# A change to a kernel

A Trainium2 kernel in raw Bass. Each change is traced through the code before it is run; then its result is given, and at the end why.

## The inputs

The reference program's inputs, by name, type and shape:

~~~text
L0_attn_x: float32 [16, 512, 128]
L0_attn_gate_w: float32 [8, 128]
L0_attn_q_w: float32 [128, 128]
L0_attn_k_w: float32 [8, 128, 128]
L0_attn_v_w: float32 [8, 128, 128]
L0_attn_fmq1_w: float32 [16, 16]
L0_attn_fmq2_w: float32 [16, 16]
L0_attn_fmk1_w: float32 [16, 16]
L0_attn_fmk2_w: float32 [16, 16]
L0_attn_norm_w: float32 [16]
L0_attn_o_w: float32 [128, 128]
L0_ffn_lin0_w: float32 [128, 128]
L0_ffn_lin0_b: float32 [128]
L0_ffn_swi1_w1: float32 [128, 128]
L0_ffn_swi1_b1: float32 [128]
L0_ffn_swi1_w2: float32 [128, 128]
L0_ffn_swi1_b2: float32 [128]
L0_ffn_gate_w: float32 [8, 128]
L0_ffn_exp_w1: float32 [8, 128, 128]
L0_ffn_exp_w3: float32 [8, 128, 128]
L0_ffn_exp_w2: float32 [8, 128, 128]
L0_ffn_sh_w1: float32 [128, 256]
L0_ffn_sh_w3: float32 [128, 256]
L0_ffn_sh_w2: float32 [256, 128]
L0_ffn_lin1_w: float32 [128, 128]
L0_ffn_lin1_b: float32 [128]
L0_ffn_swi2_w1: float32 [128, 128]
L0_ffn_swi2_b1: float32 [128]
L0_ffn_swi2_w2: float32 [128, 128]
L0_ffn_swi2_b2: float32 [128]
L0_c: float32 [16, 128]
L0_wmod: float32 [128, 768]
~~~

## The kernel

This version passes the check below. Parts that the changes do not touch are left out, as marked.

~~~python
from contextlib import ExitStack
import concourse.bass as bass
from concourse import mybir
ALU = mybir.AluOpType
ACT = mybir.ActivationFunctionType
AX = mybir.AxisListType
F32 = mybir.dt.float32
F32R = mybir.dt.float32r
BF16 = mybir.dt.bfloat16
U32 = mybir.dt.uint32
I32 = mybir.dt.int32
P = 128
D = 128
NB = 16
S = 512
NT = S // P
TILES = NB * NT
E = 8
TOPA = 2
# ... lines 20 to 26 left out
BLOCKS = tuple(-(-(NT * TOPA * n + E - 1) // 4) * 4 for n in SUPER)
NS = len(SUPER)
# ... lines 29 to 42 left out
def adaln_block(nc, x, gate_wT, q_w, k_w, v_wT, fmT, norm_c, o_wT, lin0, lin0_b, s1w1, s1b1, s1w2, s1b2, fgateT,
                ew1, ew3, ew2, shw1, shw3, shw2, lin1, lin1_b, s2w1, s2b1, s2w2, s2b2, cT, wmod, out):
    ctx = ExitStack()
    with ctx:
# ... lines 47 to 54 left out
        wide = ctx.enter_context(nc.psum_tensor("wide", [P, 4, 512], F32))
# ... lines 56 to 73 left out
        wslot = sb("wslot", [P, TILES, TOPA])
        idxs = sb("idxs", [P, TILES, TOPA], U32)
# ... lines 76 to 90 left out
        gst = kept("gst", [P, 2, NT * TOPA, D])
# ... lines 92 to 108 left out
        tw = [gst[:, i // 2, 4 * (i % 2):4 * (i % 2) + 4, :].rearrange("p a (t e) -> p (a t) e", e=E) for i in range(4)]
# ... lines 110 to 120 left out
        before = wq[:, :, :, :].rearrange("p b e i -> p (b e i)")[:, 0:E * E].rearrange("p (e f) -> p e f", e=E)
        sel127 = logit[:, :, :].rearrange("p t e -> p (t e)")
        slot, first, ends = (wfull[:, :, :].rearrange("q b t -> q (b t)")[:, NBK * i:NBK * i + NBK] for i in range(3))
        which = kept("which", [P, NBK])
# ... lines 125 to 195 left out
        s_ws = sem("slot_weights_ready")
# ... lines 197 to 206 left out
        s_scat = [sem(f"rows_scattered{s}") for s in range(NS)]
        def scatter(pool, t, k):
            s = sum(t >= NT * b for b in B0[1:])
            pool.indirect_dma_start(hs[s], bass.IndirectOffsetOnAxis(idxs[:, t, k:k + 1], 0), hq[:, t, :], None,
                                    bounds_check=BLOCKS[s] * P - 1, oob_is_err=False).then_inc(s_scat[s], 16)
# ... lines 212 to 217 left out
        def norm_stats(dve, link, mean, stats, var, t):
            link(dve.tensor_tensor(mean, stats[:, :, 1], stats[:, :, 4], ALU.add))
            link(dve.tensor_scalar(mean, mean, 0.5, None, ALU.mult))
            link(dve.tensor_tensor(t, stats[:, :, 1], stats[:, :, 4], ALU.subtract))
# ... lines 222 to 233 left out
        def tiles_of(lo, hi):
            return slice(NT * lo, NT * hi)
# ... lines 236 to 239 left out
        def chained(dve, ins):
            count[0] += 1
            ins.then_inc(s_ch, 1)
# ... lines 243 to 291 left out
        def table(dve, s, part):
            nb, nk = SUPER[s], BLOCKS[s]
            cs = slice(C0[s], C0[s + 1])
            if part < 6:
                half, step = divmod(part, 3)
                hs_ = slice(C0[s] + half * HALF, C0[s] + (half + 1) * HALF)
# ... lines 298 to 306 left out
                else:
                    chained(dve, dve.tensor_reduce(ends[:, hs_], within[:, :, :], AX.X, ALU.max))
                    if half:
# ... lines 310 to 315 left out
            elif part == 7:
                chained(dve, dve.tensor_scalar(which[:, cs], which[:, cs], float(KV), None, ALU.mult))
                chained(dve, dve.tensor_copy(expert[:, cs], which[:, cs]))
                chained(dve, dve.tensor_tensor(gap[:, cs], ends[:, cs], slot[:, cs], ALU.subtract))
            elif part == 8:
                chained(dve, dve.tensor_tensor(endrel[:, cs], ends[:, cs], first[:, cs], ALU.subtract))
# ... lines 322 to 324 left out
            else:
                ps = bank[3][:, 3 * P:3 * P + nk] if s else bank[2][:, 0:nk]
                dve.wait_ge(s_last, s + 1)
                chained(dve, dve.tensor_tensor(erel[:, C0[s] + 1:C0[s + 1]], ps[:, 0:nk - 1],
                                               first[:, C0[s] + 1:C0[s + 1]], ALU.subtract))
# ... lines 330 to 332 left out
        def slot_weights(dve, s0, s1, part):
# ... lines 334 to 336 left out
            else:
                chained(dve, dve.tensor_tensor(prod, (one, two)[part - 1], t, ALU.mult))
                chained(dve, dve.tensor_reduce(wslot[:, tiles_of(B0[s0], B0[s1]), part - 1], prod, AX.X, ALU.add))
                if part == 2:
                    dve.sem_inc(s_ws, 1)
# ... lines 342 to 355 left out
        with nc.Block() as block:
# ... lines 357 to 391 left out
            def _(pool):
                made = [0]
                def link(ins):
                    made[0] += 1
                    ins.then_inc(s_mask, 1)
# ... lines 397 to 434 left out
                for n, (w, parts) in enumerate(((w1s, w1p), (w3s, w3p), (w2s, w2p))):
                    pool.wait_ge(s_wh, n + 1)
                    pool.tensor_tensor(parts[:, 1, :, :], w[:, :, :], parts[:, 0, :, :],
                                       ALU.subtract).then_inc(s_wl, 1)
# ... lines 439 to 442 left out
                for t in range(NT * SUPER[0]):
                    if t % 3 == 0:
                        pool.wait_ge(s_qb, 9 + t // 3)
                    for k in range(TOPA):
                        scatter(pool, t, k)
            @block.scalar
            def _(act):
# ... lines 450 to 452 left out
                act.activation(q1T[:, :], bank[6][:, 0:P], ACT.Copy).then_inc(s_wcopy, 1)
                act.activation(q2T[:, :], bank[6][:, P:2 * P], ACT.Copy).then_inc(s_wcopy, 1)
                for e in range(E):
                    act.wait_ge(s_fold, 2 + e)
                    act.activation(kvv[:, e, 0:P], bank[e % 4][:, 0:P], ACT.Copy)
                    act.activation(kvv[:, e, 2 * P:3 * P], bank[e % 4][:, P:2 * P], ACT.Copy).then_inc(s_wcopy, 1)
                def deviation(n, lo, hi):
                    act.wait_ge(s_var, n)
                    tiles = tiles_of(lo, hi)
# ... lines 462 to 468 left out
                def step(i, u, at):
                    if at < NB:
                        act.wait_ge(s_xT, i + 1)
                        act.activation(hT[:, u, :], bank[0][:, :], ACT.Identity, bias=mods[:, 0, bass.ds(i, 1)],
                                       scale=mods[:, 1, bass.ds(i, 1)]).then_inc(s_hT, 1)
                    if at:
                        act.wait_ge(s_hb, i)
                        act.activation(hq[:, bass.ds((i - 1) * NT, NT), 0:D],
                                       bank[6][:, :].rearrange("p (i d) -> p i d", d=D), ACT.Copy).then_inc(s_hqh, 1)
                    if at < NB:
                        act.wait_ge(s_qp, i + 1)
                        past(act, s_qf, i - 1)
                        act.activation(q1s[:, u, :], bank[2 + 2 * u][:, :], ACT.Copy).then_inc(s_q1, 1)
                    if at:
                        act.wait_ge(s_qb, i)
                        act.activation(hq[:, bass.ds((i - 1) * NT, NT), D:ROW],
                                       bank[7][:, :].rearrange("p (i d) -> p i d", d=D), ACT.Copy).then_inc(s_hqq, 1)
                def split_weights():
                    act.wait_ge(s_w1, 16 * NW1)
                    for w, parts in ((w1s, w1p), (w3s, w3p), (w2s, w2p)):
                        act.activation(parts[:, 0, :, :], w[:, :, :], ACT.Copy).then_inc(s_wh, 1)
# ... lines 490 to 501 left out
                act.activation(linT[:, :, :], bank[3][:, 0:2 * P].rearrange("p (a c) -> p a c", c=P),
                               ACT.Copy).then_inc(s_lc, 1)
                act.wait_ge(s_lp, 1)
                for n, m in enumerate((1, 2, 4, 5)):
                    act.activation(mat[:, m, :], bank[3][:, n * P:(n + 1) * P], ACT.Copy)
                    ins = act.activation(bias[:, m:m + 1], wide[:, 0, n:n + 1], ACT.Identity, bias=bias[:, m:m + 1])
                ins.then_inc(s_lin, 1)
# ... lines 509 to 595 left out
            def _(dve):
                def link(ins):
                    chained(dve, ins)
# ... lines 599 to 604 left out
                def norm_of(n, lo, hi):
                    tiles = tiles_of(lo, hi)
# ... lines 607 to 622 left out
                for f in range(4):
                    ins = dve.tensor_tensor(fm[:, f, :], fm[:, f, :], headm[:, :], ALU.mult)
                ins.then_inc(s_bd, 1)
# ... lines 626 to 633 left out
                def normalise(b, u):
                    past(dve, s_xT, b - 1)
                    for k in range(NT):
                        t = b * NT + k
                        ins = dve.tensor_scalar(xh[:, u, k, :], x_all[:, t, :], mean[:, bass.ds(t, 1)],
                                                rstd[:, bass.ds(t, 1)], ALU.subtract, ALU.mult)
                    ins.then_inc(s_xh, 1)
# ... lines 641 to 657 left out
                def choose_second(s):
# ... lines 659 to 664 left out
                    link(dve.tensor_tensor(t, pos, m.unsqueeze(2).to_broadcast([P, NT * SUPER[s], E]), ALU.subtract))
# ... lines 666 to 705 left out
                        choice_weights(1)
                    elif i == COUNT + 8:
                        table(dve, 0, 7)
                        table(dve, 0, 8)
                        for part in range(3):
                            slot_weights(dve, 0, 1, part)
                choose_second(NS - 1)
                table(dve, 0, 9)
                choice_weights(2)
                choice_weights(3)
                for par in range(2):
                    link(dve.tensor_reduce(parity[:, par:par + 1],
                                           headm[:, :].rearrange("p (h r) -> p h r", r=2 * DK)[:, :, par * DK],
                                           AX.X, ALU.add))
                link(dve.tensor_scalar(oT[:, :], oT[:, :], normc[:, 0:1], None, ALU.mult))
                dve.wait_ge(s_cnt, NS)
                keep_counts(dve, 1, NS, wide[:, 1:NS, :])
        ph.close()
        h_all = hq[:, :, D:ROW]
        s_os = [sem("attended_stored0"), sem("attended_stored1")]
        s_g = [sem("rows_gathered0"), sem("rows_gathered1")]
        s_gw = sem("rows_weighted")
        s_gs = sem("rows_summed")
        s_gq = sem("sums_squared")
        s_cc = sem("combine_chain")
        s_on = sem("heads_normalised")
        s_onT = sem("heads_turned")
        s_onc = sem("heads_copied")
        s_y = sem("projected")
        s_yc = sem("gated")
        s_yT = sem("gated_turned")
        s_x2 = sem("residual_added")
        s_ne = sem("norm_statistics")
        s_nv = sem("norm_variance")
        s_nc = sem("deviation_chain")
        s_no = sem("norm_offset")
        s_fx = sem("ff_normalised")
        s_fT = sem("ff_turned")
        s_fh = sem("ff_modulated")
        s_w1 = sem("ff_gate_product")
        s_sg = sem("ff_gate")
        s_w2 = sem("ff_up_product")
        s_h2 = sem("ff_hidden")
        s_rl = sem("router_products")
        s_rlc = sem("router_copied")
        s_rk = sem("router_chain")
        s_x1 = sem("router_exponent")
        s_wt = sem("weights_turned")
        s_wc = sem("weights_copied")
        s_cw = sem("weights_spread")
        PERIOD, GATHER, CHAIN, ROUTE = 10, 19, 10, 33
        J1 = [C0[1] + 46 + PERIOD * b for b in range(NB)]
        assert all(J1[B0[s]] - GATHER >= C0[s + 1] + 3 for s in range(NS))
        def at(step, slot, batches=NB):
            b, rest = divmod(slot - step - J1[0], PERIOD)
            return b if rest == 0 and 0 <= b < batches else None
        def group(step, slot):
            b = at(step + 16, slot)
            return b // 4 if b is not None and b % 4 == 3 else None
        def halves_of(b):
            return gst[:, b % 2, :, :].rearrange("p (i s) d -> p i s d", s=TOPA)
        def post_pool(pool, slot):
            for k in range(NT * TOPA):
                b = at(k - GATHER, slot)
                if b is not None:
                    u, s = b % 2, sum(b >= x for x in B0[1:])
                    if k == 0:
                        for i in range(2):
                            pool.wait_ge(s_os[i], 16 * ((C0[s + 1] // 2 + 1 - i) // 2))
                        if b >= 2:
                            pool.wait_ge(s_onT, b - 1)
                    t = b * NT + k // TOPA
                    pool.indirect_dma_start(gst[:, u, k, :], None, orow[s],
                                            bass.IndirectOffsetOnAxis(idxs[:, t, k % TOPA:k % TOPA + 1], 0),
                                            bounds_check=BLOCKS[s] * P - 1, oob_is_err=False).then_inc(s_g[u], 16)
        def post_act(act, slot):
            for half in range(2):
                b = at(half - 11, slot)
                if b is not None:
                    act.wait_ge(s_g[b % 2], 16 * NT * TOPA * (b // 2 + 1))
                    act.wait_ge(s_ws, 2)
                    for k in range(4 * half, 4 * half + 4):
                        ins = act.activation(gst[:, b % 2, k, :], gst[:, b % 2, k, :], ACT.Copy,
                                             scale=wslot[:, b * NT + k // TOPA, k % TOPA:k % TOPA + 1])
                    ins.then_inc(s_gw, 1)
            b = at(-8, slot)
            if b is not None:
                act.wait_ge(s_gs, b + 1)
                act.activation(halves_of(b)[:, :, 1, :], halves_of(b)[:, :, 0, :], ACT.Square).then_inc(s_gq, 1)
            b = at(0, slot)
            if b is not None:
                act.wait_ge(s_onT, b + 1)
                act.activation(jt[:, :], bank[3][:, :], ACT.Copy).then_inc(s_onc, 1)
            b = at(1, slot)
            if b is not None:
                act.wait_ge(s_y, b + 1)
                act.activation(jm[:, :], bank[3][:, :], ACT.Copy, scale=mods[:, 2, b:b + 1]).then_inc(s_yc, 1)
            b = at(8, slot)
            if b is not None:
                act.wait_ge(s_no, b + 1)
                if b:
                    act.wait_ge(s_h2, b)
                for i in range(NT):
                    ins = act.activation(js[:, i * D:(i + 1) * D], x_all[:, b * NT + i, :], ACT.Identity,
                                         bias=offset[:, i:i + 1], scale=inv[:, NT * H + i:NT * H + i + 1])
                ins.then_inc(s_fx, 1)
            b = at(9, slot)
            if b is not None:
                act.wait_ge(s_fT, b + 1)
                act.activation(jh[:, :], bank[3][:, :], ACT.Identity, bias=mods[:, 3, b:b + 1],
                               scale=mods[:, 4, b:b + 1]).then_inc(s_fh, 1)
            b = at(13, slot)
            if b is not None:
                act.wait_ge(s_w1, b + 1)
                act.activation(js[:, :], bank[3][:, :], ACT.Silu, bias=bias[:, 1:2]).then_inc(s_sg, 1)
            r = group(2, slot)
            if r is not None:
                act.wait_ge(s_rk, ROUTE * r + 2)
                act.activation(ex[:, :, :], ex[:, :, :], ACT.Exp).then_inc(s_x1, 1)
            r = group(12, slot)
            if r is not None:
                act.wait_ge(s_wt, r + 1)
                if r:
                    act.wait_ge(s_cw, 16 * r)
                act.activation(wrow[:, :, :], bank[3][0:E * NT, :].rearrange("q (b t) -> q b t", t=P),
                               ACT.Copy).then_inc(s_wc, 1)
        def post_pe(pe, slot):
            def turn_job(src):
                for i in range(NT):
                    mm = pe.transpose(bank[3][:, i * P:(i + 1) * P], src[:, i, :], ident[:, :])
                return mm
            def by_tile(src):
                return src[:, :].rearrange("p (i d) -> p i d", d=D)
            def product(w, src):
                return pe.matmul(bank[3][:, :], w, src, start=True, stop=True)
            b = at(0, slot)
            if b is not None:
                pe.wait_ge(s_on, b + 1)
                if b:
                    pe.wait_ge(s_fh, b)
                turn_job(halves_of(b)[:, :, 1, :]).then_inc(s_onT, 1)
            b = at(1, slot)
            if b is not None:
                pe.wait_ge(s_onc, b + 1)
                product(oT[:, :], jt[:, :]).then_inc(s_y, 1)
            b = at(2, slot)
            if b is not None:
                pe.wait_ge(s_yc, b + 1)
                turn_job(by_tile(jm)).then_inc(s_yT, 1)
            b = at(9, slot)
            if b is not None:
                pe.wait_ge(s_fx, b + 1)
                pe.wait_ge(s_x2, b + 1)
                if b:
                    pe.wait_ge(s_rlc, b)
                if b >= 5 and b % 4 == 1:
                    pe.wait_ge(s_wc, (b - 5) // 4 + 1)
                turn_job(by_tile(js)).then_inc(s_fT, 1)
            b = at(13, slot)
            if b is not None:
                pe.wait_ge(s_fh, b + 1)
                if b + 1 < NB:
                    pe.wait_ge(s_x2, b + 2)
                product(mat[:, 1, :], jh[:, :]).then_inc(s_w1, 1)
            b = at(14, slot)
            if b is not None:
                pe.wait_ge(s_sg, b + 1)
                product(mat[:, 2, :], jh[:, :]).then_inc(s_w2, 1)
            b = at(15, slot)
            if b is not None:
                pe.wait_ge(s_h2, b + 1)
                for i in range(NT):
                    mm = pe.matmul(bank[3][:, i * E:(i + 1) * E], h_all[:, b * NT + i, :], gF[:, :],
                                   start=True, stop=True)
                mm.then_inc(s_rl, 1)
            r = group(12, slot)
            if r is not None:
                pe.wait_ge(s_rk, ROUTE * (r + 1))
# ... lines 884 to 888 left out
        def post_freed(dve, slot):
            b = at(2, slot)
            if b is not None:
# ... lines 892 to 895 left out
            if b is not None:
# ... lines 897 to 902 left out
            if b is not None:
# ... lines 904 to 907 left out
        def post_dve(dve, slot):
            def invert(b, lo, hi):
                r = slice(0 if b < NB else NT * H, NV if b else NT * H)
                y, v, t = inv[:, r], var[:, r], tmp[:, r]
                def link(n, ins):
                    ins.then_inc(s_nc, 1)
                    dve.wait_ge(s_nc, CHAIN * b + n)
                for n in range(lo, hi):
                    if n == 1:
                        link(n, dve.tensor_scalar(y.bitcast(I32), v.bitcast(I32), -0.5, float(0x5f3759df), ALU.mult,
                                                  ALU.add))
                    elif n % 3 == 2:
                        link(n, dve.tensor_tensor(t, y, y, ALU.mult))
                    elif n % 3 == 0:
                        link(n, dve.scalar_tensor_tensor(out=t, in0=t, scalar=-0.5, in1=v, op0=ALU.mult,
                                                         op1=ALU.mult))
                    else:
                        link(n, dve.scalar_tensor_tensor(out=y, in0=t, scalar=1.5, in1=y, op0=ALU.add,
                                                         op1=ALU.mult))
            def route(r, part):
                logits = logit[:, :, :]
                m = top[:, :]
                mb = m.unsqueeze(2).to_broadcast([P, RT, E])
                def link(n, ins):
                    ins.then_inc(s_rk, 1)
                    dve.wait_ge(s_rk, ROUTE * r + n)
                if part == 1:
                    link(1, dve.tensor_reduce(m, logits, AX.X, ALU.max))
                    link(2, dve.tensor_tensor(ex[:, :, :], logits, mb, ALU.subtract))
                elif part < 10:
                    k, later = divmod(part - 2, 2)
                    src = logits if k == 0 else left[:, :, :]
                    n = 2 + 7 * k
                    if not later:
                        link(n + 1, dve.tensor_reduce(m, src, AX.X, ALU.max))
                        link(n + 2, dve.tensor_tensor(equal[:, :, :], src, mb, ALU.is_equal))
                        link(n + 3, dve.tensor_tensor(equal[:, :, :], equal[:, :, :],
                                                      eslot[:, :].unsqueeze(1).to_broadcast([P, RT, E]), ALU.mult))
                        link(n + 4, dve.tensor_reduce(m, equal[:, :, :], AX.X, ALU.max))
                    else:
                        link(n + 5, dve.tensor_tensor(one[:, :, :], equal[:, :, :], mb, ALU.is_equal))
                        if k == 0:
                            link(n + 6, dve.tensor_copy(picked[:, :, :], one[:, :, :]))
                        else:
                            link(n + 6, dve.tensor_tensor(picked[:, :, :], picked[:, :, :], one[:, :, :], ALU.add))
                        if k < TOPF - 1:
                            link(n + 7, dve.scalar_tensor_tensor(out=left[:, :, :], in0=one[:, :, :], scalar=LOW,
                                                                 in1=src, op0=ALU.mult, op1=ALU.add))
                elif part == 10:
                    dve.wait_ge(s_x1, r + 1)
                    link(30, dve.tensor_tensor(ex[:, :, :], ex[:, :, :], picked[:, :, :], ALU.mult))
                    link(31, dve.tensor_reduce(m, ex[:, :, :], AX.X, ALU.add))
                else:
                    link(32, dve.reciprocal(m, m))
                    if r:
                        dve.wait_ge(s_wt, r)
                    link(33, dve.tensor_tensor(wq[:, :, :, :].rearrange("p b e i -> p b i e"),
                                               ex[:, :, :].rearrange("p (b i) e -> p b i e", i=NT),
                                               m.rearrange("p (b i) -> p b i", i=NT).unsqueeze(3)
                                               .to_broadcast([P, 4, NT, E]), ALU.mult))
            b = at(-9, slot)
            if b is not None:
                dve.wait_ge(s_gw, 2 * b + 2)
                gv = halves_of(b)
                dve.tensor_tensor(gv[:, :, 0, :], gv[:, :, 0, :], gv[:, :, 1, :], ALU.add).then_inc(s_gs, 1)
            b = at(-7, slot)
            if b is not None:
                v = var[:, 0:NT * H]
                dve.wait_ge(s_gq, b + 1)
                dve.tensor_reduce(v.rearrange("p (i h) -> p i h", h=H),
                                  halves_of(b)[:, :, 1, :].rearrange("p i (h d) -> p i h d", d=DK), AX.X,
                                  ALU.add).then_inc(s_cc, 1)
                dve.wait_ge(s_cc, 2 * b + 1)
                dve.tensor_scalar(v, v, 1.0 / DK, EPS, ALU.mult, ALU.add).then_inc(s_cc, 1)
                dve.wait_ge(s_cc, 2 * b + 2)
            b = at(3, slot)
            if b is not None:
                dve.wait_ge(s_x2, b + 1)
                for i in range(NT):
                    ins = dve.bn_stats(bst[:, i, :], x_all[:, b * NT + i, :])
                ins.then_inc(s_ne, 1)
            b = at(4, slot)
            if b is not None:
                dve.wait_ge(s_ne, 2 * b + 1)
                for i in range(NT):
                    ins = dve.bn_aggr(mv[:, i, :], bst[:, i, :])
                ins.then_inc(s_ne, 1)
                dve.wait_ge(s_ne, 2 * b + 2)
                dve.tensor_scalar(var[:, NT * H:NV], mv[:, :, 1], EPS, None, ALU.add).then_inc(s_nv, 1)
                dve.wait_ge(s_nv, b + 1)
            for step, ops in ((-5, (1, 4)), (-4, (4, 8)), (-3, (8, CHAIN + 1))):
                b = at(step, slot, NB + 1)
                if b is not None:
                    invert(b, *ops)
                    if step == -3 and b:
                        dve.scalar_tensor_tensor(out=offset[:, :], in0=mv[:, :, 0], scalar=-1.0,
                                                 in1=inv[:, NT * H:NV], op0=ALU.mult,
                                                 op1=ALU.mult).then_inc(s_no, 1)
            b = at(-2, slot)
            if b is not None:
                gv = halves_of(b)
                r = inv[:, 0:NT * H].rearrange("p (i h) -> p i h", h=H)
                dve.tensor_tensor(gv[:, :, 1, :].rearrange("p i (h d) -> p i h d", d=DK),
                                  gv[:, :, 0, :].rearrange("p i (h d) -> p i h d", d=DK),
                                  r.unsqueeze(3).to_broadcast([P, NT, H, DK]), ALU.mult).then_inc(s_on, 1)
            for part in range(1, 12):
                r = group(part, slot)
                if r is not None:
                    route(r, part)
        def store_weights(sp, r):
            sp.wait_ge(s_wc, r + 1)
            sp.dma_start(cw[4 * r:4 * r + 4].rearrange("b q t -> q b t"), wrow[:, :, :]).then_inc(s_cw, 16)
        s_cb = [sem("weight_rows_loaded0"), sem("weight_rows_loaded1")]
        def rows_of(u, lo, hi):
            return hq[:, (u * E + lo) * NT:(u * E + hi) * NT, 0:D]
        def load_weights(sp, b):
            if b % 4 == 0:
                sp.wait_ge(s_cw, 16 * (b // 4 + 1))
            sp.dma_start(rows_of(b % 2, 0, E),
                         cw[b].unsqueeze(0).to_broadcast([P, E * NT, P])).then_inc(s_cb[b % 2], 16)
        ph = ExitStack()
        def tb(name, shape, dt=F32):
            return ph.enter_context(nc.sbuf_tensor(name, shape, dt))
        rows = tb("rows", [P, 3, 2, ROW])
        turned = tb("turned", [P, 3, 2, 2, P])
        k1s = tb("k1s", [P, 2, P])
        kx = tb("kx", [P, 2, 2, 2 * P])
        vx = tb("vx", [P, 6, H, 2 * DK])
        att = tb("att", [P, 2, 4, 2 * P])
        sh = tb("sh", [P, 2, P])
        kf, km, qm, sm = (hq[:, 4 * i:4 * i + 4, 0:D] for i in range(4))
        assert NT * B0[1] >= 16
        oTs = tb("oTs", [P, 2 * P])
        ob = tb("ob", [P, 2, 2, D])
        s_ld = [sem(f"rows_loaded{i}") for i in range(3)]
        s_t = sem("rows_turned")
        s_te = sem("turned_copied")
        s_kv = sem("k_v_products")
        s_ve = sem("k1_v_copied")
        s_vz = sem("zeros_between")
        s_kf = sem("k_features")
        s_km = sem("k_features_masked")
        s_kt = sem("k_turned")
        s_kx = sem("k_heads_split")
        s_qm = sem("q_masked")
        s_s = sem("scores_ready")
        s_a = sem("scores_masked")
        s_st = sem("states_ready")
        s_sh = sem("states_masked")
        s_sm = sem("states_summed")
        s_o = sem("attended")
        s_oc = sem("attended_copied")
        s_ot = sem("attended_turned")
        s_oe = sem("attended_rows_ready")
        def here(g):
            return 0 <= g < PAIRS
        def is_block(n):
            return 0 <= n < NBK
        ITERATIONS = range(-6, NBK)
        with nc.Block() as block:
            @block.gpsimd
            def _(pool):
                sent = [NT * TOPA * B0[1]]
                pool.wait_ge(s_routed, 2)
                def scatters(n):
                    for s in range(1, NS):
                        lo, hi = NT * TOPA * B0[s], NT * TOPA * B0[s + 1]
                        begin, end = max(C0[s - 1] - 6, 0), C0[s] - 14
                        while lo <= sent[0] < hi and (sent[0] - lo) * (end - begin) <= (n - begin) * (hi - lo):
                            if sent[0] == lo:
                                pool.wait_ge(s_z[s], 16)
                            scatter(pool, sent[0] // TOPA, sent[0] % TOPA)
                            sent[0] += 1
                for n in ITERATIONS:
                    if n > 0:
                        pool.wait_ge(s_a, n)
                    post_pool(pool, n)
                    scatters(n)
                assert sent[0] == NT * TOPA * NB
            @block.sync
            def _(sp):
                hv = [t.rearrange("(g a p) w -> g p a w", a=2, p=P) for t in hs]
                ov = [t.rearrange("(g a p) d -> g p a d", a=2, p=P) for t in orow]
                def part(g):
                    s = sum(2 * g >= c for c in C0[1:])
                    return s, g - C0[s] // 2
                def load(g):
                    s, i = part(g)
                    if i == 0:
                        sp.wait_ge(s_scat[s], 16 * NT * TOPA * SUPER[s])
                    if g >= 3:
                        sp.wait_ge(s_t, g - 2)
                    sp.dma_start(rows[:, g % 3, :, :], hv[s][i]).then_inc(s_ld[g % 3], 16)
                def store(g):
                    sp.wait_ge(s_oe, g + 1)
                    s, i = part(g)
                    sp.dma_start(ov[s][i], ob[:, g % 2, :, :]).then_inc(s_os[g % 2], 16)
                for g in range(3):
                    load(g)
                for h in range(-3, PAIRS):
                    if 3 <= h + 6 < PAIRS:
                        load(h + 6)
                    if here(h):
                        store(h)
                    if 2 * h == J1[3] + 30:
                        store_weights(sp, 0)
            @block.scalar
            def _(act):
                def keep_turned(g):
                    act.wait_ge(s_t, g + 1)
                    if g >= 3:
                        act.wait_ge(s_s, 2 * g - 4)
                        act.wait_ge(s_qm, 2 * g - 4)
                    act.activation(turned[:, g % 3, :, :, :].rearrange("p k a c -> p (k a c)"), bank[0][:, :],
                                   ACT.Copy).then_inc(s_te, 1)
                def keep_products(n):
                    act.wait_ge(s_kv, n + 1)
                    if n >= 2:
                        act.wait_ge(s_kf, n - 1)
                    act.activation(k1s[:, n % 2, :], bank[1][:, 0:P], ACT.Copy)
                    if n >= 6:
                        act.wait_ge(s_o, n - 5)
                    act.activation(vx[:, n % 6, :, 0:DK], bank[1][:, P:2 * P].rearrange("q (h d) -> q h d", d=DK),
                                   ACT.Copy).then_inc(s_ve, 1)
                def split_heads(g):
# ... lines 1133 to 1135 left out
                    for par in range(2):
                        ins = act.activation(kx[:, g % 2, par, :], bank[0][:, 0:2 * P], ACT.Copy,
                                             scale=parity[:, par:par + 1])
                    ins.then_inc(s_kx, 1)
                def mask_k(n):
# ... lines 1141 to 1145 left out
                    act.activation(km[:, n % 4, :], kf[:, n % 4, :], ACT.Copy,
                                   scale=kmask[:, n:n + 1]).then_inc(s_km, 1)
                def keep_outputs(g):
# ... lines 1149 to 1151 left out
                    act.activation(oTs[:, :], bank[2][:, 0:2 * P], ACT.Copy).then_inc(s_oc, 1)
                def output_rows(g):
# ... lines 1154 to 1157 left out
                    act.activation(ob[:, g % 2, :, :].rearrange("p a d -> p (a d)"), bank[0][:, 2 * P:4 * P],
                                   ACT.Copy).then_inc(s_oe, 1)
# ... lines 1160 to 1177 left out
            def _(pe):
# ... lines 1179 to 1232 left out
                def states(g, n):
# ... lines 1234 to 1236 left out
                    for step, semaphore in ((0, s_onc), (1, s_yc), (2, s_x2), (9, s_fh), (13, s_sg),
                                            (14, s_h2), (15, s_rlc)):
                        for slot in (n - 2, n - 1):
                            b = at(step, slot)
                            if b is not None:
                                pe.wait_ge(semaphore, b + 1)
                    for slot in (n - 2, n - 1):
                        if group(12, slot) is not None:
# ... lines 1245 to 1291 left out
            def _(dve):
# ... lines 1293 to 1328 left out
                dve.wait_ge(s_scat[0], 16 * NT * TOPA * SUPER[0])
# ... lines 1330 to 1344 left out
                    if is_block(n + 2):
                        sum_state(n + 2)
                    late_tables(dve, n)
                    post_freed(dve, n)
                    post_dve(dve, n)
        ph.close()
        ph = ExitStack()
        hp = tb("hp", [P, 2, 2, S], F32R)
        s_hl = sem("hidden_parts")
        def hidden_parts(pool, b, u):
            pool.wait_ge(s_h2, b + 1)
            h = h_all[:, b * NT:(b + 1) * NT, :]
            high, low = (hp[:, u, k, :].rearrange("p (i d) -> p i d", d=D) for k in range(2))
            pool.tensor_copy(high, h)
            pool.drain()
            pool.tensor_tensor(low, h, high, ALU.subtract).then_inc(s_hl, 1)
        RING = 3
        eg, ep = (kvw[:, i * RING * S:(i + 1) * RING * S].rearrange("p (r t) -> p r t", t=S) for i in range(2))
        epp = tb("epp", [P, RING, 2, S], F32R)
        ys = tb("ys", [P, S])
        tg = tb("tg", [P, S])
        t2 = tb("t2", [P, S])
        t3 = tb("t3", [P, S])
        fin = tb("fin", [P, 2, NT, D])
        NU = E + SH
        UNITS = NB * NU
        BEHIND = 3
        SUM, T2, T3, T4 = 3, 3, 4, 6
        gate_bank = (bank[1], bank[2])
        up_bank = (bank[4], bank[5], bank[6])
        s_eg = sem("expert_products")
        s_es = sem("expert_gate")
        s_eu = sem("expert_gate_weighted")
        s_ep = sem("expert_hidden")
        s_eh = sem("expert_hidden_high")
        s_el = sem("expert_hidden_low")
        s_ey = sem("expert_sum_parts")
        s_yk = sem("expert_sum_copied")
        s_t2 = sem("tail_gate_product")
        s_t2c = sem("tail_gate")
        s_t3 = sem("tail_up_product")
        s_t3c = sem("tail_hidden")
        s_t4 = sem("tail_scaled")
        s_t5 = sem("tail_turned")
        s_fin = sem("result_ready")
        s_out = [sem("result_stored0"), sem("result_stored1")]
        with nc.Block() as block:
            @block.gpsimd
            def _(pool):
                for b in range(2):
                    hidden_parts(pool, b, b)
                for k in range(UNITS):
                    b, n = divmod(k, NU)
                    if n < E:
                        if n == 0:
                            pool.wait_ge(s_cb[b % 2], 16 * (b // 2 + 1))
                        pool.wait_ge(s_es, k + 1)
                        g = eg[:, k % RING, :].rearrange("p (i t) -> p i t", t=P)
                        pool.tensor_tensor(g, g, rows_of(b % 2, n, n + 1), ALU.mult).then_inc(s_eu, 1)
                    post_pool(pool, NBK + k)
                    if n == 3 and 0 < b < NB - 1:
                        pool.wait_ge(s_eg, NU * b)
                        hidden_parts(pool, b + 1, (b + 1) % 2)
            @block.sync
            def _(sp):
                ov = out.rearrange("b (i p) d -> b p i d", p=P)
                load_weights(sp, 0)
                load_weights(sp, 1)
                for b in range(NB):
                    if b + 2 < NB:
                        sp.wait_ge(s_eu, E * (b + 1))
                        if (b + 2) % 4 == 0:
                            store_weights(sp, (b + 2) // 4)
                        load_weights(sp, b + 2)
                    sp.wait_ge(s_fin, b + 1)
                    sp.dma_start(ov[b], fin[:, b % 2, :, :]).then_inc(s_out[b % 2], 16)
                for u in range(2):
                    sp.wait_ge(s_out[u], 16 * (NB // 2))
            @block.tensor
            def _(pe):
                def up(k):
                    b, n = divmod(k, NU)
                    if n == 0:
                        pe.wait_ge(s_hl, b + 1)
                    if k >= RING:
                        pe.wait_ge(s_ep, k - RING + 1)
                    if k >= 2:
                        pe.wait_ge(s_es, k - 1)
                    for ps, w in ((gate_bank[k % 2], w1p), (up_bank[k % RING], w3p)):
                        for wk, hk in PASSES:
                            mm = pe.matmul(ps[:, :], w[:, wk, n, :], hp[:, b % 2, hk, :], start=(wk + hk == 0),
                                           stop=(hk == 1))
                    mm.then_inc(s_eg, 1)
                def down(k):
                    b, n = divmod(k, NU)
                    pe.wait_ge(s_el, k + 1)
                    if n == 0 and b:
                        pe.wait_ge(s_yk, b)
                    for wk, hk in PASSES:
                        mm = pe.matmul(bank[0][:, :], w2p[:, wk, n, :], epp[:, k % RING, hk, :],
                                       start=(n + wk + hk == 0), stop=(n == NU - 1 and hk == 1))
                    mm.then_inc(s_ey, 1)
                def tail(b, n):
                    if n == T2:
                        pe.wait_ge(s_yk, b + 1)
                        pe.matmul(bank[7][:, :], mat[:, 4, :], ys[:, :], start=True, stop=True).then_inc(s_t2, 1)
                    elif n == T3:
                        pe.wait_ge(s_t2c, b + 1)
                        pe.matmul(bank[7][:, :], mat[:, 5, :], ys[:, :], start=True, stop=True).then_inc(s_t3, 1)
                    elif n == T4:
# ... lines 1455 to 1458 left out
                for k in range(UNITS + NU):
# ... lines 1460 to 1462 left out
                    post_pe(pe, NBK + k)
                    if b:
                        tail(b - 1, n)
                    if BEHIND <= k < UNITS + BEHIND:
                        down(k - BEHIND)
            @block.scalar
            def _(act):
                def tail(b, n):
                    if n == SUM:
                        act.wait_ge(s_ey, NU * b + NU)
                        act.activation(ys[:, :], bank[0][:, :], ACT.Copy).then_inc(s_yk, 1)
                    if n == T2 + 1:
                        act.wait_ge(s_t2, b + 1)
                        act.activation(tg[:, :], bank[7][:, :], ACT.Silu, bias=bias[:, 4:5]).then_inc(s_t2c, 1)
                    elif n == T3 + 1:
                        act.wait_ge(s_t3c, b + 1)
                        act.activation(t3[:, :], t2[:, :], ACT.Copy, scale=mods[:, 5, b:b + 1]).then_inc(s_t4, 1)
                for k in range(UNITS + NU):
                    b, n = divmod(k, NU)
                    if b:
                        tail(b - 1, n)
                    if b < NB:
                        act.wait_ge(s_eg, k + 1)
                        act.activation(eg[:, k % RING, :], gate_bank[k % 2][:, :], ACT.Silu).then_inc(s_es, 1)
                    if 1 <= k <= UNITS:
                        act.wait_ge(s_ep, k)
                        if k > RING:
                            act.wait_ge(s_ey, k - RING)
                        act.activation(epp[:, (k - 1) % RING, 0, :], ep[:, (k - 1) % RING, :],
                                       ACT.Copy).then_inc(s_eh, 1)
                    post_act(act, NBK + k)
            @block.vector
            def _(dve):
                def tail(b, n):
                    if n == T3 + 1:
                        dve.wait_ge(s_t3, b + 1)
                        dve.wait_ge(s_t2c, b + 1)
                        dve.scalar_tensor_tensor(out=t2[:, :], in0=bank[7][:, :], scalar=bias[:, 5:6], in1=tg[:, :],
                                                 op0=ALU.add, op1=ALU.mult).then_inc(s_t3c, 1)
                    elif n == T4 + 1:
                        dve.wait_ge(s_t5, b + 1)
                        if b >= 2:
                            dve.wait_ge(s_out[b % 2], 16 * (b // 2))
                        dve.tensor_tensor(fin[:, b % 2, :, :], bank[7][:, :].rearrange("p (i d) -> p i d", d=D),
                                          x_all[:, b * NT:(b + 1) * NT, :], ALU.add).then_inc(s_fin, 1)
                for k in range(UNITS + NU):
                    b, n = divmod(k, NU)
                    post_freed(dve, NBK + k)
                    if b:
                        tail(b - 1, n)
                    if 1 <= k <= UNITS:
                        dve.wait_ge(s_eh, k)
                        dve.tensor_tensor(epp[:, (k - 1) % RING, 1, :], ep[:, (k - 1) % RING, :],
                                          epp[:, (k - 1) % RING, 0, :], ALU.subtract).then_inc(s_el, 1)
                    if b < NB:
                        if n < E:
                            dve.wait_ge(s_eu, E * b + n + 1)
                        else:
                            dve.wait_ge(s_es, k + 1)
                        dve.tensor_tensor(ep[:, k % RING, :], up_bank[k % RING][:, :], eg[:, k % RING, :],
                                          ALU.mult).then_inc(s_ep, 1)
                    post_dve(dve, NBK + k)
        ph.close()
        pp.close()
        pa.close()
def kernel(**inputs):
    import numpy as np
    import concourse.bacc as bacc
    from concourse.bass_utils import run_bass_kernel_spmd as run
    a = {k.removeprefix("L0_"): np.asarray(v) for k, v in inputs.items()}
    t = lambda m: np.ascontiguousarray(np.swapaxes(m, -1, -2))
    col = lambda v: np.ascontiguousarray(v.reshape(-1, 1))
    laid = {
        "x": a["attn_x"], "gate_wT": t(a["attn_gate_w"]), "q_w": a["attn_q_w"], "k_w": a["attn_k_w"],
        "v_wT": t(a["attn_v_w"]),
        "fmT": np.stack([np.tile(t(a[f"attn_fm{n}_w"]), (8, 8)) for n in ("q1", "q2", "k1", "k2")]),
        "norm_c": col(np.tile(a["attn_norm_w"], 8)), "o_wT": t(a["attn_o_w"]),
        "lin0": a["ffn_lin0_w"], "lin0_b": col(a["ffn_lin0_b"]), "s1w1": a["ffn_swi1_w1"], "s1b1": col(a["ffn_swi1_b1"]),
        "s1w2": a["ffn_swi1_w2"], "s1b2": col(a["ffn_swi1_b2"]), "fgateT": t(a["ffn_gate_w"]),
        "ew1": a["ffn_exp_w1"], "ew3": a["ffn_exp_w3"], "ew2": a["ffn_exp_w2"],
        "shw1": a["ffn_sh_w1"], "shw3": a["ffn_sh_w3"], "shw2": a["ffn_sh_w2"],
        "lin1": a["ffn_lin1_w"], "lin1_b": col(a["ffn_lin1_b"]), "s2w1": a["ffn_swi2_w1"], "s2b1": col(a["ffn_swi2_b1"]),
        "s2w2": a["ffn_swi2_w2"], "s2b2": col(a["ffn_swi2_b2"]), "cT": t(a["c"]), "wmod": a["wmod"],
    }
    nc = bacc.Bacc("TRN2", target_bir_lowering=False, num_devices=1)
    arrays, args = {}, {}
    for name, v in laid.items():
        arrays[f"in_{name}"] = np.ascontiguousarray(v)
        args[name] = nc.dram_tensor(f"in_{name}", v.shape, mybir.dt.from_np(v.dtype), kind="ExternalInput").ap()
    args["out"] = nc.dram_tensor("out_0", (NB, S, D), F32, kind="ExternalOutput").ap()
    adaln_block(nc, **args)
    r = run(nc, [arrays], core_ids=[0])
    return r.results[0]["out_0"]
~~~

## The check

Each version is built for the chip and then run in the instruction-level simulator with its race detector on. The run must end, and the outputs must be finite and agree with the reference within bounds. A version can fail by a data race, a semaphore race, a deadlock, NaN or inf, wrong values, a read of memory that it has not written, or a refusal by the build. The simulator fills memory that was never written with NaN and refuses most reads of bytes that still belong to an earlier tile.

## Change 1, to the kernel above

~~~diff
--- before.py
+++ after.py
@@ -753,7 +753,7 @@
         s_wt = sem("weights_turned")
         s_wc = sem("weights_copied")
         s_cw = sem("weights_spread")
-        PERIOD, GATHER, CHAIN, ROUTE = 10, 19, 10, 33
+        PERIOD, GATHER, CHAIN, ROUTE = 10, 18, 10, 33
         J1 = [C0[1] + 46 + PERIOD * b for b in range(NB)]
         assert all(J1[B0[s]] - GATHER >= C0[s + 1] + 3 for s in range(NS))
         def at(step, slot, batches=NB):
@@ -775,20 +775,14 @@
                         if b >= 2:
                             pool.wait_ge(s_onT, b - 1)
                     t = b * NT + k // TOPA
+                    landed = 16 * (NT * TOPA * (b // 2) + k - 1)
+                    if landed > 0:
+                        pool.wait_ge(s_g[u], landed)
                     pool.indirect_dma_start(gst[:, u, k, :], None, orow[s],
                                             bass.IndirectOffsetOnAxis(idxs[:, t, k % TOPA:k % TOPA + 1], 0),
                                             bounds_check=BLOCKS[s] * P - 1, oob_is_err=False).then_inc(s_g[u], 16)
         def post_act(act, slot):
-            for half in range(2):
-                b = at(half - 11, slot)
-                if b is not None:
-                    act.wait_ge(s_g[b % 2], 16 * NT * TOPA * (b // 2 + 1))
-                    act.wait_ge(s_ws, 2)
-                    for k in range(4 * half, 4 * half + 4):
-                        ins = act.activation(gst[:, b % 2, k, :], gst[:, b % 2, k, :], ACT.Copy,
-                                             scale=wslot[:, b * NT + k // TOPA, k % TOPA:k % TOPA + 1])
-                    ins.then_inc(s_gw, 1)
-            b = at(-8, slot)
+            b = at(-7, slot)
             if b is not None:
                 act.wait_ge(s_gs, b + 1)
                 act.activation(halves_of(b)[:, :, 1, :], halves_of(b)[:, :, 0, :], ACT.Square).then_inc(s_gq, 1)
@@ -829,6 +823,15 @@
                     act.wait_ge(s_cw, 16 * r)
                 act.activation(wrow[:, :, :], bank[3][0:E * NT, :].rearrange("q (b t) -> q b t", t=P),
                                ACT.Copy).then_inc(s_wc, 1)
+            for half in range(2):
+                b = at(half - 10, slot)
+                if b is not None:
+                    act.wait_ge(s_g[b % 2], 16 * NT * TOPA * (b // 2 + 1))
+                    act.wait_ge(s_ws, 2)
+                    for k in range(4 * half, 4 * half + 4):
+                        ins = act.activation(gst[:, b % 2, k, :], gst[:, b % 2, k, :], ACT.Copy,
+                                             scale=wslot[:, b * NT + k // TOPA, k % TOPA:k % TOPA + 1])
+                    ins.then_inc(s_gw, 1)
         def post_pe(pe, slot):
             def turn_job(src):
                 for i in range(NT):
@@ -965,12 +968,12 @@
                                                ex[:, :, :].rearrange("p (b i) e -> p b i e", i=NT),
                                                m.rearrange("p (b i) -> p b i", i=NT).unsqueeze(3)
                                                .to_broadcast([P, 4, NT, E]), ALU.mult))
-            b = at(-9, slot)
+            b = at(-8, slot)
             if b is not None:
                 dve.wait_ge(s_gw, 2 * b + 2)
                 gv = halves_of(b)
                 dve.tensor_tensor(gv[:, :, 0, :], gv[:, :, 0, :], gv[:, :, 1, :], ALU.add).then_inc(s_gs, 1)
-            b = at(-7, slot)
+            b = at(-6, slot)
             if b is not None:
                 v = var[:, 0:NT * H]
                 dve.wait_ge(s_gq, b + 1)
@@ -1076,6 +1079,8 @@
                         while lo <= sent[0] < hi and (sent[0] - lo) * (end - begin) <= (n - begin) * (hi - lo):
                             if sent[0] == lo:
                                 pool.wait_ge(s_z[s], 16)
+                            if sent[0] > lo + 1:
+                                pool.wait_ge(s_scat[s], 16 * (sent[0] - lo - 1))
                             scatter(pool, sent[0] // TOPA, sent[0] % TOPA)
                             sent[0] += 1
                 for n in ITERATIONS:
~~~

### Trace

1. The hunks, in order.
- `GATHER` goes from 19 to 18, so the eight gathers of batch b sit at steps -18 to -11.
- `post_pool` gains `pool.wait_ge(s_g[u], landed)` before each gather into `gst[:, u, k, :]`.
- In `post_act`, the `wslot` scaling moves from steps -11, -10 to -10, -9 and to the end of the slot. The square moves from -8 to -7.
- In `post_dve`, the sum moves from -9 to -8 and the square reduction into `var[:, 0:NT*H]` from -7 to -6.
- In `scatters`, a wait on `s_scat[s]` is added.

2. Timetable of batch b, with J = J1[b]: the last gather is at J-11 and ACT scales halves at J-10 and J-9. DVE sums at J-8, ACT squares at J-7, DVE reduces at J-6, and inversion starts at J-5. Each stage is later than its producer. The assert `J1[B0[s]] - GATHER >= C0[s + 1] + 3` gains one slot of slack, so it still holds.

3. Could the reduction at J-6 meet the norm work? J-6 of b is step 4 of b-1, which writes `var[:, NT * H:NV]`, disjoint columns. `s_cc` is waited to 2b+2 inside the block, before `invert(b, 1, 4)` at J-5. The previous inversion ended ten slots earlier, each link waited. This closes.

4. Could moving the scaling down the ACT slot form a cycle? At J-10, which is step 0 of b-1, ACT first waits `s_onT` for b, then copies, then waits `s_g` and scales. The PE transpose of b-1 needs `s_on` for b-1, from DVE at step -2 of b-1, eight slots earlier. At J-9 ACT waits `s_y` for b-1, which PE gives after `s_onc` from the slot before. Neither needs the scaling of b. `s_gw` still counts 2b+2 and `s_ws` 2 is still waited.

5. Reuse of `gst[:, u]`: gather b starts at J-18, which is step 2 of b-2. `pool.wait_ge(s_onT, b - 1)` at k = 0 covers the transpose of b-2, and that follows its scale, sum, square and normalisation through `s_gw`, `s_gs`, `s_gq` and `s_on`. No data access is left unordered here. For b = 0 and 1 nothing of the same phase precedes, and the earlier `tw` use is not moved beyond its place by a later start.

6. The new wait in numbers, b = 0, u = 0. For k = 0 and 1, `landed` is -16 and 0, so there is no wait. Gathers 0 and 1 are therefore issued with nothing between them, both incrementing `s_g[0]` by 16. At k = 2, `landed` is 16 while the total in flight is 32. At k = 7 the wait is for 96 after seven issues, total 112. For b = 2, k = 0, it is 16 * 7 = 112, already passed because ACT's 128 lies behind `s_onT`. At k = 1 it is 128, with one new gather in flight and 128 already reached. At k = 2 it is 144 with two new gathers in flight. For b = 14 (b//2 = 7) and k = 7, it is 16 * 62 = 992 against 1008 issued.

7. Which increments can meet 16 at k = 2? The Trainium skill's page "DMA: Bandwidth & Descriptors" states that each DMA's 16 increments come from engines finishing independently, and that DMAs on one queue are not ordered in completion. Gather 0 may have given 10 and gather 1 six, or gather 1 all 16. So the threshold does not identify gather 0. The same page warns that two DMAs in flight sharing one semaphore let an intermediate wait pass early.

8. Does anything order gather 1's increments after that wait? Pool issued gather 1 before it, with only the no-wait case ahead. The parity split `s_g[u]` separates batches, not gathers within a batch. Nothing closes it. ACT's wait, 128 * (b//2 + 1), is a full total and stays unambiguous. So data remain protected while the pacing wait is ambiguous.

9. `scatters` has the same form. With `sent[0] = lo + 2`, the wait is for 16 on `s_scat[s]` while scatters lo and lo+1 can both be outstanding. The following wait, 32, faces three issued. `load` waits for the full count, so its data are safe.

10. Can the added waits hang? Each asks for less than has been issued by that same engine, so the DMAs alone satisfy it. No values change either, since the operands of the moved operations are identical.

11. The moved pipeline is expected to hold. The fault met is the first pacing wait with two outstanding DMAs on one semaphore, whether in `post_pool` or `scatters`. It is present in program order on every schedule, though harmless to values. The forecast is a semaphore race, with remaining doubt about whether the detector treats a Pool queue's increments as ordered.

Verdict before the run: it fails with a semaphore race (chance of passing: 27 in 100).

### Result

The version failed with a semaphore race.

~~~text
SemaphoreRace: Pool (I-1698) waits for semaphore $151 rows_scattered1 >= 16, which can be met by Pool (I-1690) (incremented it to 16) and also by Pool (I-1694) (incremented it to 32): on hardware the wait may pass after either.
~~~

## Trying a fix

Step 9 found this: on $151 `rows_scattered1`, I-1690 and I-1694 are scatters `lo` and `lo + 1`, and I-1698 waits for 16 with both outstanding. Step 7 gives the same fault for `s_g[u]`. Waiting for the full total before every second DMA still allows two in flight.

~~~diff
--- before.py
+++ after.py
@@ -776,6 +776,6 @@
                             pool.wait_ge(s_onT, b - 1)
                     t = b * NT + k // TOPA
-                    landed = 16 * (NT * TOPA * (b // 2) + k - 1)
-                    if landed > 0:
+                    landed = 16 * (NT * TOPA * (b // 2) + k)
+                    if landed > 0 and k % 2 == 0:
                         pool.wait_ge(s_g[u], landed)
                     pool.indirect_dma_start(gst[:, u, k, :], None, orow[s],
@@ -1080,6 +1080,6 @@
                             if sent[0] == lo:
                                 pool.wait_ge(s_z[s], 16)
-                            if sent[0] > lo + 1:
-                                pool.wait_ge(s_scat[s], 16 * (sent[0] - lo - 1))
+                            if sent[0] > lo and (sent[0] - lo) % 2 == 0:
+                                pool.wait_ge(s_scat[s], 16 * (sent[0] - lo))
                             scatter(pool, sent[0] // TOPA, sent[0] % TOPA)
                             sent[0] += 1
~~~

Each wait now counts every increment issued so far on its semaphore, and later ones are issued after it, so no subset can meet it. The DMAs waited for are already issued, so they need nothing further from Pool and no cycle forms. Full-count waits in `load` and `post_act` are unchanged. The remaining risk is a second fault from the moved pipeline stages, some of whose neighbours are in left-out lines; the printed ones close. Chance of passing: 88 in 100.

The patched version passed the check.

The run confirms that full totals on `s_scat[s]` and `s_g[u]` satisfy the check; the patched version was not run on a chip. The patch cures the fault and sets a bound of two DMAs in flight on each semaphore that it waits for in `scatters` and `post_pool`. It gives up the overlap between one pair and the next: an even-numbered gather or scatter now waits for the one just before it. No run tested the `s_g[u]` hunk alone, so its need is not proven.

## Why change 1 failed

The Trainium skill's page "DMA: Bandwidth & Descriptors" gives the rule: DMAs sharing a semaphore complete independently, so an intermediate count does not say which has landed. Before the change, the full totals awaited in `load` and `post_act` guarded the reads of these rows, and they still do.

On a chip the wait could pass early, as the page says. It would only let the next scatter issue sooner, which the kernel before the change allows with no wait at all.

The trace in hindsight. The forecast was right. Steps 7 and 9 decided it.

Step 4 is false in "eight slots earlier": step -2 of b-1 is J-12, two slots before J-10. Step 3 is false in "ended ten slots earlier": step -3 of b-1 is J-13, eight slots before `invert` at J-5. Step 6 is false in "with nothing between them": gathers 0 and 1 stand in successive slots, and Pool waits on `s_a` between them. That wait does not cover the landing of gather 0, and no wait on `s_g[0]` stands between the two. None of these slips changes a conclusion.

The result settles step 11's doubt: the detector does not take increments from Pool's queue as ordered. It reported the wait in `scatters`. The `post_pool` wait had the same form but was not reported; the patched version makes both wait for full totals. Its pass agrees with steps 2 to 5, which expected the moved stages to hold.

To carry over. When a change adds a wait on a semaphore that several DMAs increment, list the increments that the wait does not count. Each must be ordered after the wait or after the increments that the wait counts. If one is ordered after neither, and the wait is not already met by increments known to have landed, the wait is a semaphore race, even when it only paces the issue.
